# A change to a kernel

A Trainium2 kernel in raw Bass. Each change is traced through the code before it is run; then its result is given, and at the end why.

## The inputs

From the reference program:

~~~python
kernel_name = 'mk_adaln_d1_jaxref_r4_69b49a'
~~~

The reference program's inputs, by name, type and shape:

~~~text
L0_attn_out: float32 [4, 2048, 256]
L0_attn_Ww: float32 [256, 256]
L0_attn_Wr: float32 [256, 256]
L0_attn_decay: float32 [4]
L0_attn_log_alpha: float32 [4]
L0_ffn_w1_w: float32 [1024, 256]
L0_ffn_w1_s: float32 [1024]
L0_ffn_w2_w: float32 [1024, 256]
L0_ffn_w2_s: float32 [1024]
L0_ffn_h1_w: float32 [1024, 1024]
L0_ffn_h1_s: float32 [1024]
L0_ffn_h2_w: float32 [1024, 1024]
L0_ffn_h2_s: float32 [1024]
L0_ffn_w3_w: float32 [256, 1024]
L0_ffn_w3_s: float32 [256]
L0_c: float32 [4, 256]
L0_wmod: float32 [256, 1536]
~~~

## The kernel

This version passes the check below. Parts that the changes do not touch are left out, as marked.

~~~python
from contextlib import ExitStack
import numpy as np
import concourse.bass as bass
from concourse import mybir
F32 = mybir.dt.float32
F32R = mybir.dt.float32r
I32 = mybir.dt.int32
U16 = mybir.dt.uint16
ACT = mybir.ActivationFunctionType
ALU = mybir.AluOpType
AX = mybir.AxisListType
P = 128
B, T, D = 4, 2048, 256
H, DH, C = 4, 64, 64
HID = 1024
KT = D // P
HK = HID // P
NB = B // 2
NP = NB * (H // 2)
STEPS = T // C
TOK = NB * P
HB = C // 2
SB = 8
FS = SB - 1
MASKS = 3
PASS = 12
EPS = 1e-5
# ... lines 28 to 31 left out
BLOCKS = BLK_W3 + HK * KT
SLOT = 8
SLOTS = BLOCKS // SLOT
UNIT_SLOTS = 2
CO_E, CO_DIST, CO_ID = 0, 1, 2
CO_FIRST = CO_ID + P
CO_EYE = CO_FIRST
CO_SUB = CO_EYE + SB
CO_MASK = CO_SUB + HB // SB
CO_BLK = CO_MASK + MASKS * C
CO_UP = CO_BLK + 2
CO_TURN = CO_UP + C
CO_ROW = CO_TURN + P
CO_N = CO_ROW + P
CHECKS = {0: (0,), 1: (1,), 2: (2, 3, 4, 5, 6), 3: (7, 8, 9), 4: (10,)}
ROUNDS_ACT = {2: (7,)} | {3 + k: (8 + k,) for k in range(8)}
ROUNDS_POOL = {0: (0, 1, 2, 3), 1: (4, 5, 6)} | {3 + k: (16 + k,) for k in range(6)}
def constants():
    c = np.zeros((P, CO_N), np.float32)
    p = np.arange(P)[:, None]
    j, i = p % C, np.arange(C)[None, :]
    c[:, CO_ID:CO_ID + P] = np.eye(P)
    c[:, CO_EYE:CO_EYE + SB] = j % SB == np.arange(SB)[None, :]
    c[:, CO_SUB:CO_SUB + HB // SB] = j % HB // SB == np.arange(HB // SB)[None, :]
    c[:, CO_MASK:CO_MASK + C] = (j // SB == i // SB) & (j > i)
    c[:, CO_MASK + C:CO_MASK + 2 * C] = (j // HB == i // HB) & (j // SB > i // SB)
    c[:, CO_MASK + 2 * C:CO_MASK + 3 * C] = (j >= HB) & (i < HB)
    c[:, CO_BLK:CO_BLK + 2] = j // HB == np.arange(2)[None, :]
    c[:, CO_UP:CO_UP + C] = i > j
    c[:, CO_DIST] = np.abs(p[:, 0] - (C - 1))
    c[:, CO_TURN:CO_TURN + P] = (p // C == p.T // C) & (j + j.T == C - 1)
    c[C - 1, CO_ROW:CO_ROW + P] = 1.0
    c[:, CO_E] = np.e
    return c
def half(k):
    return slice(C * k, C * k + C)
def adaln_block(nc, x, wts, wv, wr, wmod, cT, scales, s3, decay, const, out):
    with ExitStack() as ctx:
        def sb(name, shape, dt=F32, c=ctx):
            return c.enter_context(nc.sbuf_tensor(name, [P] + list(shape), dt))
        def sem(name):
            return ctx.enter_context(nc.semaphore(name))
        def sems(name, n):
            return [sem(f"{name}{i}") for i in range(n)]
        main(nc, ctx, sb, sem, sems, x, wts, wv, wr, wmod, cT, scales, s3, decay, const, out)
def main(nc, ctx, sb, sem, sems, x, wts, wv, wr, wmod, cT, scales, s3, decay, const, out):
    pow_dram = nc.dram_tensor("decay_powers", (H, P), F32, kind="Internal").ap()
    duo = [ctx.enter_context(nc.psum_tensor(f"duo{i}", [P, 2, 512], F32)) for i in range(2)]
    solo = [ctx.enter_context(nc.psum_tensor(f"solo{i}", [P, 512], F32)) for i in range(2)]
    mlp = [ctx.enter_context(nc.psum_tensor(f"mlp{i}", [P, 512], F32)) for i in range(2)]
# ... lines 82 to 91 left out
    cb1 = sb("cb1", [KT, B])
    sbm = sb("sbm", [KT, B])
# ... lines 94 to 100 left out
    state = sb("state", [NP, 2, DH])
# ... lines 102 to 107 left out
    NPAIR = H // 2
    DEC_PAIR, DEC_ALL, DEC_ALPHA = slice(0, NPAIR), slice(NPAIR, NPAIR + H), slice(NPAIR + H, NPAIR + H + 2 * NPAIR)
# ... lines 110 to 130 left out
    wmod_in, hi_in = sems("wmod_in", 2), sems("hi_in", SLOTS // UNIT_SLOTS)
# ... lines 132 to 134 left out
    rounded, checked, flag_col, flag_row, flag_set = sems("rounded", 2), sem("checked"), sem("flag_col"), sem("flag_row"), sem("flag_set")
    spread_done, mod_full, gates_spread, col_full = (sem(k) for k in (
        "spread_done", "mod_full", "gates_spread", "col_full"))
    shift_ready, gates_ready, cols_ready, near_tables, tables_ready, heads_ready, wr_ready = (sem(k) for k in (
        "shift_ready", "gates_ready", "cols_ready", "near_tables", "tables_ready", "heads_ready", "wr_ready"))
# ... lines 140 to 154 left out
    gram = sb("gram", [2, NP, C])
    intra = [sb(f"intra{i}", [2, NP, C]) for i in range(2)]
    rg = sb("rg", [NP, 2, C])
    near, cross, far = (sb(k, [2, NP, C]) for k in ("near", "cross", "far"))
# ... lines 159 to 178 left out
    h2 = sb("h2", [KT, NB, P])
# ... lines 180 to 188 left out
    ss_floor, rinv_ready, r_ready, gah_ready, base_ready = (sem(k) for k in (
        "ss_floor", "rinv_ready", "r_ready", "gah_ready", "base_ready"))
# ... lines 191 to 206 left out
    ln2_stats, ln2_mv, ln2_ve, ln2_rstd, xn2_ready = (sem(k) for k in (
        "ln2_stats", "ln2_mv", "ln2_ve", "ln2_rstd", "xn2_ready"))
    h2T_full, h2_ready, xh_ready, xl_ready = sem("h2T_full"), sem("h2_ready"), sem("xh_ready"), sem("xl_ready")
# ... lines 210 to 216 left out
    layers = [(name, m, 0) for name in ("l1", "l2", "l3") for m in range(HK)]
    late = [("l3", m, 0) for m in range(HK)]
    def listed(first, columns, between):
        items = list(first)
        for item in columns:
            items += [item] + between.get(item[:2], [])
        return items
# ... lines 224 to 234 left out
        ("l2", 1): [("keys", 0, 0)],
        ("l2", 2): [("join", 0, 0), ("square", 0, 2)],
        ("l2", 3): [("length", 0, 2)],
        ("l2", 4): [("n", 3, 1), ("state", 0, 0)],
        ("l2", 5): [("unit", 0, 2)],
        ("l2", 6): [("attn_out", 0, 0), ("residual", 0, 2)],
    })
    alone = [(*item, 0) if len(item) == 2 else item for item in (
        ("check", 0), ("ready", 0), ("start", 0), ("spread", 0), ("tables", 0), ("gram", 0), ("heads", 0), ("check", 1), ("values", 0), ("gates", 0),
        ("intra", 0), ("fs", 0), ("fs", 1), ("fs", 2), ("fs", 3), ("expand", 0), ("far", 0), ("stats", 0, 1), ("check", 2), ("residual", 0), ("n", 1), ("norm", 0, 1),
        ("n", 2), ("heads", 1), ("square", 0, 1), ("n", 3), ("length", 0, 1), ("wr", 0), ("round", 0), ("keys", 0), ("solve", 0), ("unit", 0, 1), ("start", 0, 1),
        ("solve", 1), ("gram", 1, 1), ("check", 3), ("state", 0), ("fs", 0, 1), ("fs", 1, 1), ("rg", 0, 1), ("round", 1), ("attn_out", 0),
        ("values", 0, 1), ("check", 4), ("pred", 0, 1), ("inter", 0, 1))]
    opening = [(*item, 0) for item in (
        ("norm2", 0), ("residual", 0), ("flag", 0), ("turn", 0), ("flag", 1), ("ln2", 0), ("ln2", 1), ("u", 0), ("intra", 0), ("fs", 2),
        ("parts", 0), ("fs", 3), ("round", 2), ("silu", 0))]
    second = listed([], layers[:2 * HK], {
        ("l1", 0): [("expand", 0, 0), ("far", 0, 0)],
        ("l1", 2): [("n", 1, 0)],
        ("l1", 4): [("n", 2, 0)],
        ("l1", 7): [("n", 3, 0), ("stats", 0, 1)],
        ("l2", 0): [("round", 3, 0), ("norm", 0, 1)],
        ("l2", 1): [("round", 4, 0), ("keys", 0, 0), ("solve", 0, 0), ("square", 0, 1)],
        ("l2", 2): [("round", 5, 0), ("length", 0, 1)],
        ("l2", 3): [("round", 6, 0), ("solve", 1, 0), ("unit", 0, 1)],
        ("l2", 4): [("round", 7, 0), ("state", 0, 0)],
        ("l2", 5): [("round", 8, 0), ("start", 0, 1)],
        ("l2", 6): [("round", 9, 0), ("attn_out", 0, 0), ("residual", 0, 1)],
        ("l2", 7): [("round", 10, 0), ("values", 0, 1), ("gram", 0, 1), ("intra", 0, 1)],
    })
    third = listed([("rg", 0, 0)], late + layers[:2 * HK], {
        ("l3", 0): [("norm2", 0, 0), ("fs", 0, 0)],
        ("l3", 1): [("pred", 0, 0), ("inter", 0, 0), ("turn", 0, 0), ("u", 0, 0), ("fs", 1, 0)],
        ("l3", 2): [("fs", 2, 0), ("stats", 0, 1)],
        ("l3", 3): [("fs", 3, 0)],
        ("l3", 4): [("ln2", 0, 0), ("expand", 0, 0), ("norm", 0, 1)],
        ("l3", 5): [("ln2", 1, 0)],
        ("l3", 6): [("n", 1, 0), ("far", 0, 0), ("residual", 0, 1), ("square", 0, 1)],
        ("l3", 7): [("parts", 0, 0), ("silu", 0, 0), ("length", 0, 1), ("n", 2, 0), ("y", 0, 0), ("unit", 0, 1), ("y", 1, 0), ("n", 3, 0)],
        ("l1", 0): [("start", 0, 1)],
        ("l1", 2): [("gram", 0, 1), ("intra", 0, 1)],
        ("l1", 4): [("fs", 0, 1)],
        ("l1", 5): [("fs", 1, 1)],
# ... lines 278 to 288 left out
    def low_halves(words):
        return words.bitcast(U16).rearrange("p (n two) -> p two n", two=2)[:, 0, :]
# ... lines 291 to 303 left out
    def of_step(name, k, n):
        return n - 1 if name == "l3" else n
    def begun(n, items):
        if items is mixed:
            return min(n + 2, STEPS) if isinstance(n, int) else n + 2
        return 3 if items is third else n + 1
    def first_step(step):
        step(0, 0, alone)
        step(1, 1, opening)
    def run(eng, step):
        step(1, 1, second)
        step(2, 0, third)
        passes = (STEPS - 5) // PASS
        with nc.Fori(0, passes, engines=(eng.engine,), hint_back_edge=True) as i:
            for j in range(PASS):
                step(PASS * i + 3 + j, (3 + j) % 2, mixed)
        for n in range(3 + PASS * passes, STEPS + 2):
            step(n, n % 2, mixed)
    def after(eng, semaphore, value):
        if not isinstance(value, int) or value > 0:
            eng.wait_ge(semaphore, value)
    def tokens(dram, c, t):
        rows = slice(t * C, (t + 1) * C) if isinstance(t, int) else bass.ds(t * C, C)
        return dram[c::2, rows, :].rearrange("b p d -> p b d")
    def second_one(a):
        return isinstance(a, int) and a == 1
    def x_of(a):
        return y if second_one(a) else xin
    def h_of(a):
        return x1[1] if second_one(a) else h
    def turned_h(a):
        return mlp[0][:] if second_one(a) else duo[0][:, 0, :]
    def turned_r(a):
        return mlp[1][:] if second_one(a) else duo[0][:, 1, :]
    def grams(a, e):
        bank = mlp[e] if second_one(a) else duo[1][:, e, :]
        return bank[:, 0:NP * (C + 1)].rearrange("p (q n) -> p q n", n=C + 1)
    gated = [mlp[0], mlp[1], solo[0]]
    def nth(n, k):
        return HK * n - (HK - 1 - k)
# ... lines 344 to 346 left out
    def quarter(c, i):
        return slice(C * c + HB * i, C * c + HB * i + HB)
    def of_head(ap):
        return ap.rearrange("p (k n) -> p k n", n=HB)
    pair_of = [(b, hp) for b in range(NB) for hp in range(H // 2)]
    UNITS = 3 * HK + 2 * NB
    unit = {key[:2]: u for u, key in enumerate(layers)} | {("y", b): 3 * HK + 2 * b for b in range(NB)}
    def units_done(m, u):
        return UNITS * m - (UNITS - 1 - u)
    def store_last(eng, c):
        for b in range(NB):
            eng.wait_ge(y_last[b], 1)
            eng.dma_start(tokens(out, c, STEPS - 1)[:, b:b + 1, :], y[half(c), b:b + 1, :]).then_inc(y_out, 16)
    with nc.Block() as block:
        @block.sync
        def _(sp):
            def load(parts):
                for dst, blk, count in parts:
                    sp.dma_start(w_full[:, dst:dst + count, :],
                                 wts[blk // SLOT].rearrange("p (b n) -> p b n", n=P)[:, blk % SLOT:blk % SLOT + count, :]).then_inc(w_in, 32 // len(parts))
# ... lines 367 to 379 left out
            def load_late(m):
                for k in range(HK):
                    if k == 0:
                        sp.wait_ge(l_full[1], nth(m, HK - 1))
                    else:
                        sp.wait_ge(l_full[2], nth(m, k - 1))
                    load([(0, BLK_H2 + HK * k, HK)])
            def load_last(m):
                for k in range(NB):
                    if k == 0:
                        sp.wait_ge(l_full[2], nth(m, HK - 1))
                    else:
                        sp.wait_ge(y_full[k - 1], m)
                    load([(0, BLK_W3, SLOT)])
                    sp.wait_ge(y_half[k], m)
                    load([(0, BLK_W3 + SLOT, SLOT)])
            def program(general):
                run(sp, lambda *args: step(general, *args))
            def keys(p):
                kg_rows = kg[p][:].rearrange("p (b q) e d -> p b (q e d)", b=NB)
                for c in range(2):
                    sp.dma_start(kg_rows[C * c + 1:C * c + C], r[C * c:C * c + C - 1]).then_inc(keys_in, 16)
                    sp.dma_start(kg_rows[C * c:C * c + 1], last[C * c:C * c + 1]).then_inc(keys_in, 16)
            def last_token(n):
                sp.wait_ge(keys_in, 64 * (n + 1))
                for c in range(2):
                    sp.dma_start(last[C * c:C * c + 1], r[C * c + C - 1:C * c + C]).then_inc(last_in, 16)
            def load_tokens(t):
                for c in range(2):
                    sp.dma_start(xin[half(c)], tokens(x, c, t)).then_inc(x_in, 16)
            def attention(a, p):
                sp.wait_ge(base_ready, a + 1)
                if not isinstance(a, int) or a + 1 < STEPS:
                    load_tokens(a + 1)
                sp.wait_ge(r_ready, a + 1)
                keys(p)
                last_token(a)
# ... lines 417 to 433 left out
                    load_layers(n)
                if items is second:
                    attention(n + 1, 1 - g)
            sp.dma_start(dec[:], decay).then_inc(decay_in, 16)
            sp.dma_start(con[:, 0:CO_FIRST], const[:, 0:CO_FIRST]).then_inc(first_in, 16)
            load_tokens(0)
            sp.dma_start(con[:, CO_FIRST:CO_N], const[:, CO_FIRST:CO_N]).then_inc(const_in, 16)
            sp.wait_ge(wmod_in[1], 16)
            for i in range(SLOTS // UNIT_SLOTS):
                if i >= 2:
                    sp.wait_ge(hi_in[i - 2], 16 * UNIT_SLOTS)
                if i == 2:
                    sp.wait_ge(pow_in, 32)
                for u in range(UNIT_SLOTS * i, UNIT_SLOTS * (i + 1)):
                    sp.dma_start(w_raw[:, SLOT * u:SLOT * (u + 1), :].rearrange("p b n -> p (b n)"), wts[u]).then_inc(hi_in[i], 16)
                if i == 1:
                    for c in range(2):
                        sp.dma_start(y[half(c)], tokens(x, c, 1)).then_inc(x_next, 16)
                if i == 2:
                    sp.wait_ge(cleared, 1)
                    sp.wait_ge(r_ready, 1)
                    keys(0)
                if i == 4:
                    last_token(0)
            sp.wait_ge(base_ready, 1)
            load_tokens(2)
            sp.wait_ge(r_ready, 2)
            keys(1)
            last_token(1)
            sp.wait_ge(flag_set, 1)
            any_bits = sp.value_load(flag_i[0:1, 0:1], min_val=0, max_val=1)
            with sp.If(any_bits > 0):
# ... lines 466 to 470 left out
        def _(pool):
            def rsqrt(dst, src, done):
                pool.tensor_tensor(dst[:], src[:], minus_half[:, 0:src.shape[1]], ALU.pow).then_inc(done, 1)
            def stats(a):
                pool.wait_ge(ln1_ve, a + 1)
                rsqrt(rstd1, ve1, ln1_rstd)
            def length(a):
                pool.wait_ge(ss_floor, a + 1)
                rsqrt(rinv, ssm, rinv_ready)
            def masked(dst, mask, e):
                return pool.tensor_tensor(dst[:, e].rearrange("p (b q) n -> p b (q n)", b=NB),
                                          gram[:, e].rearrange("p (b q) n -> p b (q n)", b=NB),
                                          level_mask[:, mask, e].rearrange("p q n -> p (q n)").unsqueeze(1).to_broadcast([P, NB, P]), ALU.mult)
            def step(n, g, items):
                def part(name, k, a, p):
                    now = a + 1
                    if name == "round":
                        for u in ROUNDS_POOL.get(k, ()):
                            slot = slice(SLOT * u, SLOT * (u + 1))
                            pool.wait_ge(checked, u // UNIT_SLOTS + 1)
                            pool.tensor_copy(w_hi[:, slot, :], w_raw[:, slot, :]).then_inc(rounded[1], 1)
                    if name == "ready":
                        pool.wait_ge(near_tables, 1)
                    if name == "stats":
                        stats(a)
                    if name == "length":
                        length(a)
                    if name == "residual":
                        if items is alone:
                            pool.wait_ge(gates_ready, NB)
                        if items is opening:
                            pool.wait_ge(xn2_ready, n)
                        pool.wait_ge(h_ready, now)
                        after(pool, x1_ready, a - 1)
                        pool.tensor_tensor(base[p][:], h_of(a)[:], ga, ALU.mult).then_inc(gah_ready, 1)
                        pool.wait_ge(gah_ready, now)
                        pool.tensor_tensor(base[p][:], x_of(a)[:], base[p][:], ALU.add).then_inc(base_ready, 1)
                    if name == "rg":
                        if items is alone:
                            pool.wait_ge(heads_ready, 1)
                        pool.wait_ge(rT_ready, now)
                        pool.tensor_tensor(rg[:].rearrange("p (b q) c n -> p b (q c) n", b=NB),
                                           rT[p][:].rearrange("p (b q) c n -> p b (q c) n", b=NB)[:, :, :, 1:C + 1],
                                           head_decay[:].rearrange("p q c n -> p (q c) n").unsqueeze(1).to_broadcast([P, NB, H, C]),
                                           ALU.mult).then_inc(rg_ready, 1)
                    if name == "gram":
                        for e in range(2):
# ... lines 518 to 533 left out
                    if name == "inter":
                        pool.wait_ge(inter_full, a)
                        by_head = state[:].rearrange("p (b q) c d -> p b q (c d)", b=NB)
                        pool.tensor_tensor(by_head, by_head, chunk_decay[:].unsqueeze(1).unsqueeze(3).to_broadcast([P, NB, H // 2, 2 * DH]),
                                           ALU.mult).then_inc(state_decayed, 1)
                    if name == "attn_out":
                        pool.wait_ge(ln2_ve, now)
# ... lines 541 to 543 left out
            pool.wait_ge(first_in, 16)
            pool.tensor_scalar(edec[:, 0:NPAIR + H], dec[:, 0:NPAIR + H], -1.0, None, ALU.mult).then_inc(pool_done, 1)
            pool.tensor_copy(edec[:, DEC_ALPHA], dec[:, DEC_ALPHA]).then_inc(pool_done, 1)
            pool.memset(chunk_decay[:], float(C)).then_inc(pool_done, 1)
# ... lines 548 to 563 left out
        def _(act):
            def block_diagonal(a):
                act.wait_ge(inv_t_ready[1], a + 1)
                after(act, own_full, a)
                after(act, mi_full, a)
                for i in range(2):
                    ins = act.activation(diag[:, :, HB * i:HB * (i + 1)], inv8_t[:], ACT.Copy, scale=con[:, CO_BLK + i:CO_BLK + i + 1])
                ins.then_inc(diag_ready, 1)
            def new_values(a):
                act.wait_ge(vn_full, a + 1)
                act.copy(vn[:].rearrange("p q e n -> p (q e n)"), solo[1][:]).then_inc(vn_ready, 1)
            def step(n, g, items):
                def part(name, k, a, p):
                    now = a + 1
                    if name == "check":
                        for i in CHECKS[k]:
                            act.wait_ge(hi_in[i], 16 * UNIT_SLOTS)
                            after(act, checked, i)
                            words = w_raw[:, UNIT_SLOTS * SLOT * i:UNIT_SLOTS * SLOT * (i + 1), :].rearrange("p b n -> p (b n)")
                            act.activation(low_bits[:], low_halves(words), ACT.Copy, accum_out=slot_low[:, i:i + 1]).then_inc(checked, 1)
                    if name == "round":
                        for u in ROUNDS_ACT.get(k, ()):
                            slot = slice(SLOT * u, SLOT * (u + 1))
                            act.wait_ge(checked, u // UNIT_SLOTS + 1)
                            act.copy(w_hi[:, slot, :], w_raw[:, slot, :]).then_inc(rounded[0], 1)
                    if name == "spread":
                        act.wait_ge(gate_done, 5)
                        act.copy(gate_cols[:].rearrange("p g k b n -> p (g k b) n"),
                                 gate_col[:].rearrange("p g k b -> p (g k b)").unsqueeze(2).to_broadcast([P, 2 * KT * B, C])).then_inc(gates_wide, 1)
                    if name == "gates":
                        for b in range(NB):
                            act.wait_ge(gates_spread, b + 1)
                            act.copy(mods[:, b, 2:4, :], mlp[b][:].rearrange("p (k d) -> p k d", k=2)).then_inc(gates_ready, 1)
                        act.wait_ge(cols_ready, 1)
                        act.wait_ge(small_in, 6 * 16)
                    if name == "start":
                        act.wait_ge(hT_full, now)
                        act.copy(hT[:].rearrange("p k b n -> p (k b n)"), turned_h(a)).then_inc(hT_ready, 1)
                    if name == "values":
                        act.wait_ge(v_full, now)
                        act.copy(v[p][:].rearrange("p b n -> p (b n)"), solo[0][:]).then_inc(v_ready, 1)
                    if name == "gram":
                        act.wait_ge(gram_full, now)
                        after(act, far_ready, a)
                        for e in range(2):
                            act.copy(gram[:, e], grams(a, e)[:, :, 0:C]).then_inc(gram_ready[e], 1)
                    if name == "inter":
                        act.wait_ge(inter_full, a)
# ... lines 612 to 614 left out
                    if name == "lead" or name == "solve" and k == 0:
                        act.wait_ge(own_full, now)
                        for c in range(2):
                            ins = act.copy(vn[quarter(c, 0)].rearrange("p q e n -> p (q e n)"), solo[1][quarter(c, 0), :])
                        ins.then_inc(own_ready, 1)
                        act.wait_ge(mi_full, now)
                        act.activation(mi[:].rearrange("p k n -> p (k n)"), duo[0][:, 1, 2 * NP * HB:4 * NP * HB], ACT.Copy, scale=-1.0).then_inc(mi_ready, 1)
                    if name == "join" or name == "solve" and k == 1:
                        new_values(a)
                    if name == "ln2":
                        if k == 0:
                            act.wait_ge(h2T_full, n)
                        for b in range(B):
                            cols = slice(k * TOK + b * C, k * TOK + b * C + C)
                            ins = act.activation(h2[:].rearrange("p k b n -> p (k b n)")[:, cols], solo[1][:, cols], ACT.Identity,
                                                 bias=sbm[:, k, b:b + 1], scale=cb1[:, k, b:b + 1])
                        ins.then_inc(h2_ready, 1)
                    if name == "silu":
                        after(act, silu_loaded, n - 1)
# ... lines 634 to 643 left out
                    if name in ("l2", "l3"):
# ... lines 645 to 651 left out
                        act.activation(full[k % 2][:], mlp[k % 2][:, 0:TOK], ACT.Gelu, scale=s)
                        act.activation(act_hi[layer % 2][:, k, :], mlp[k % 2][:, 0:TOK], ACT.Gelu, scale=s).then_inc(l_act[layer], 1)
                walk(part, n, g, items)
            act.dma_start(cT_sb[:], cT).then_inc(c_in, 16)
            for i, cols in enumerate((slice(0, 2 * D), slice(2 * D, 6 * D))):
                act.dma_start(wmod_sb[:, :, cols], wmod[:, :, cols]).then_inc(wmod_in[i], 16)
            for dst, src in ((s3_sb[:], s3), (scale_sb[:], scales), (wv_sb[:], wv), (wr_sb[:], wr), (wr_turned[half(0)], wr[half(1)]), (wr_turned[half(1)], wr[half(0)])):
                act.dma_start(dst, src).then_inc(small_in, 16)
# ... lines 660 to 676 left out
        def _(dve):
            def norm_stats(src, st, mv, ve, count, stats_done, mv_done, ve_done):
                for b in range(NB):
                    ins = dve.bn_stats(st[:, b, :], src[:, b, :])
                ins.then_inc(stats_done, 1)
                dve.wait_ge(const_in, 16)
                dve.wait_ge(stats_done, count)
                for b in range(NB):
                    ins = dve.bn_aggr(mv[:, b, :], st[:, b, :])
                ins.then_inc(mv_done, 1)
                dve.wait_ge(mv_done, count)
                dve.tensor_scalar(ve[:], mv[:, :, 1], EPS, None, ALU.add).then_inc(ve_done, 1)
# ... lines 689 to 720 left out
            def first_part(a):
                dve.wait_ge(first_full, a + 1)
                dve.transpose(square_t[:].rearrange("p k n -> p (k n)"), duo[1][:, 0, 0:2 * NP * HB]).then_inc(square_ready, 1)
                dve.tensor_tensor(first_two[:], inv, of_head(duo[1][:, 0, 2 * NP * HB:4 * NP * HB]), ALU.subtract).then_inc(first_ready, 1)
            def step_part(a):
                dve.wait_ge(step_full, a + 1)
                dve.tensor_copy(step_n.rearrange("p k n -> p (k n)"), duo[0][:, 0, 0:2 * NP * HB]).then_inc(step_ready, 1)
                dve.wait_ge(step_ready, a + 1)
                dve.transpose(step_nt[:].rearrange("p k n -> p (k n)"), step_n.rearrange("p k n -> p (k n)")).then_inc(step_t_ready, 1)
            def step(n, g, items):
                def low_part(layer, k):
                    dve.tensor_tensor(act_lo[layer % 2][:, k, :], full[k % 2][:], act_hi[layer % 2][:, k, :].bitcast(F32),
                                      ALU.subtract).then_inc(l_ready[layer], 1)
                def part(name, k, a, p):
# ... lines 735 to 781 left out
                    if name == "fs" and k > 0:
                        for j in (2 * k - 1, 2 * k):
# ... lines 784 to 786 left out
                            dve.wait_ge(term_ready[j - 1], 2 * now - 1)
                            dve.tensor_tensor(sub_term[:], sub_row[:], low[:, :, j:j + 1].to_broadcast([P, 2 * NP, SB]), ALU.mult).then_inc(term_ready[j - 1], 1)
                            dve.wait_ge(term_ready[j - 1], 2 * now)
                            dve.tensor_tensor(sub[:], sub[:], sub_term[:], ALU.subtract).then_inc(sub_ready[j], 1)
                    if name == "expand":
                        dve.wait_ge(sub_ready[FS - 1], now)
                        dve.tensor_tensor(inv.rearrange("p k (a n) -> p k a n", n=SB), sub[:].unsqueeze(2).to_broadcast([P, 2 * NP, HB // SB, SB]),
                                          con[:, CO_SUB:CO_SUB + HB // SB].unsqueeze(1).unsqueeze(3).to_broadcast([P, 2 * NP, HB // SB, SB]),
                                          ALU.mult).then_inc(inv_ready[0], 1)
                        dve.wait_ge(inv_ready[0], now)
                        after(dve, diag_ready, a)
# ... lines 798 to 806 left out
                    if name == "n" and k == 3:
                        dve.wait_ge(rest_full, now)
                        dve.tensor_tensor(inv, first_two[:], of_head(duo[1][:, 1, 0:2 * NP * HB]), ALU.add).then_inc(inv_ready[1], 1)
                        dve.wait_ge(inv_ready[1], now)
                        dve.transpose(inv8_t[:].rearrange("p k n -> p (k n)"), inv.rearrange("p k n -> p (k n)")).then_inc(inv_t_ready[1], 1)
                    if name == "state":
# ... lines 813 to 820 left out
                        else:
                            dve.wait_ge(o_state_ready, a)
                            dve.tensor_tensor(o, o, outputs, ALU.add).then_inc(oT_ready, 1)
                            dve.wait_ge(state_decayed, a)
                            dve.tensor_tensor(s, s, change, ALU.add).then_inc(state_ready, 1)
                    if name == "attn_out":
                        xo = x1[g]
                        dve.wait_ge(base_ready, now)
                        dve.wait_ge(ao_full, now)
                        dve.tensor_tensor(xo[:], duo[1][:, 0, :].rearrange("p (b n) -> p b n", b=NB),
                                          ga, ALU.mult).then_inc(ao_scaled, 1)
                        dve.wait_ge(ao_scaled, now)
                        dve.tensor_tensor(xo[:], xo[:], base[p][:], ALU.add).then_inc(x1_ready, 1)
                        dve.wait_ge(x1_ready, now)
                        norm_stats(xo, st2, mv2, ve2, now, ln2_stats, ln2_mv, ln2_ve)
                    if name == "norm2":
                        dve.wait_ge(ln2_rstd, n)
                        for b in range(NB):
                            ins = dve.scalar_tensor_tensor(xn2[:, b, :], x1[1 - g][:, b, :], mv2[:, b, 0:1], rstd2[:, b:b + 1].to_broadcast([P, D]),
                                                           ALU.subtract, ALU.mult)
                        ins.then_inc(xn2_ready, 1)
                    if name == "parts":
                        dve.wait_ge(h2_ready, KT * n)
                        flat = h2[:].rearrange("p k b n -> p k (b n)")
                        dve.tensor_copy(xh[:], flat).then_inc(xh_ready, 1)
                        dve.wait_ge(xh_ready, n)
                        dve.tensor_tensor(xl[:], flat, xh[:].bitcast(F32), ALU.subtract).then_inc(xl_ready, 1)
                    if name == "l1":
                        dve.wait_ge(l_act[0], nth(n, k))
                        if k >= 3:
                            dve.wait_ge(l_ready[0], nth(n, k - 3))
                        up, s = gated[k % 3][:, TOK:2 * TOK], scale_sb[:, 1, k:k + 1]
                        dve.scalar_tensor_tensor(full[k % 3][:], up, s, gate[k % 2][:], ALU.mult, ALU.mult).then_inc(prod_ready, 1)
                    if name in ("l2", "l3"):
                        layer, m = (1 if name == "l2" else 2), of_step(name, k, n)
                        dve.wait_ge(l_act[layer], nth(m, k))
                        low_part(layer, k)
                    if name == "y":
                        m = n - 1
                        dve.wait_ge(y_full[k], m)
                        if k == 0:
                            after(dve, y_out, 32 * (m - 1))
                        dve.tensor_tensor(y[:, k, :], mlp[k][:, 0:D], gbs[:, k, :], ALU.mult).then_inc(y_mid[k], 1)
                        dve.wait_ge(y_mid[k], m)
                        ins = dve.tensor_tensor(y[:, k, :], y[:, k, :], x1[g][:, k, :], ALU.add)
# ... lines 866 to 870 left out
            def tables():
# ... lines 872 to 882 left out
                ins.then_inc(tables_ready, 1)
            def heads():
                dve.wait_ge(pow_full, 2)
                for e in range(2):
                    for c in range(2):
                        row_pow = solo[1][half(e), e * NPAIR * C:(e + 1) * NPAIR * C].rearrange("p (q n) -> p q n", n=C)
                        ins = dve.tensor_copy(head_decay[half(e), :, c, :], row_pow)
                ins.then_inc(heads_ready, 1)
            def flag(k):
                if k == 0:
                    dve.wait_ge(checked, SLOTS // UNIT_SLOTS)
                    dve.tensor_reduce(any_low[:], slot_low[:], AX.X, ALU.max).then_inc(flag_col, 1)
                if k == 1:
                    dve.wait_ge(flag_row, 1)
                    dve.tensor_reduce(row_low[0:1, :], duo[1][0:1, 1, 0:P], AX.X, ALU.max).then_inc(flag_col, 1)
                    dve.wait_ge(flag_col, 2)
                    dve.tensor_scalar(flag_i[0:1, :], row_low[0:1, :], 0.0, None, ALU.is_gt).then_inc(flag_set, 1)
            def columns():
                dve.wait_ge(col_full, 1)
                for k in range(KT):
                    dve.tensor_copy(sbm[:, k, :], mlp[0][:, B * k:B * k + B])
                    ins = dve.tensor_scalar(cb1[:, k, :], mlp[0][:, B * (KT + k):B * (KT + k + 1)], 1.0, None, ALU.add)
                ins.then_inc(cols_ready, 1)
# ... lines 906 to 940 left out
        def _(pe):
            def program(general):
                run(pe, lambda *args: step(general, *args))
            def first_term(m, e, q, c, i):
                rows = quarter(c, i)
                return pe.matmul(of_head(duo[0][rows, 0, 0:2 * NP * HB])[:, m, :], inv8_t[rows, m, :], cross[rows, e, q, HB * i:HB * (i + 1)], start=True, stop=True)
            def square_and_term(m, rows):
                return pe.matmul(duo[1][rows, 0, :].rearrange("p (t k n) -> p t k n", t=2, n=HB)[:, :, m, :], step_nt[rows, m, :],
                                 step_and_inv[rows, :, m, :], start=True, stop=True)
            def inner(m, e, q, c):
                return pe.matmul(of_head(duo[0][quarter(c, 0), 1, 2 * NP * HB:4 * NP * HB])[:, m, :], far[quarter(c, 1), e, q, 0:HB],
                                 diag[quarter(c, 1), m, HB:C], start=True, stop=True)
            def own(p, m, e, q, rows, cols, closes):
                b, hp = pair_of[q]
                hd = 2 * hp + e
                return pe.matmul(solo[1][rows, q * P + DH * e:q * P + DH * e + DH], diag[rows, m, cols],
                                 v[p][rows, b, hd * DH:(hd + 1) * DH], start=m == 0, stop=closes)
            def corner(m, e, q, c):
                return pe.matmul(solo[1][quarter(c, 1), q * P + DH * e:q * P + DH * e + DH], mi[quarter(c, 0), m, :],
                                 vn[quarter(c, 0), q, e, :], start=False, stop=m == 2 * NP - 1)
            def step(general, n, g, items):
                def weights_in(m, u):
                    pe.wait_ge(w_in, 32 * units_done(m, u))
                def product(dst, w, parts, is_first, is_last):
                    for i, part in enumerate(parts):
                        general_ops = (w[1], part.bitcast(F32)) if general else (w[0], part)
                        mm = pe.matmul(dst, *general_ops, start=is_first and i == 0, stop=is_last and i == 1)
                    return mm
                def layer(name, k):
                    bank = gated[k % 3] if name == "l1" else mlp[k % 2]
                    m = of_step(name, k, n)
                    if name == "l1":
                        if k == 2:
                            pe.wait_ge(v_ready, begun(n, items))
                        if k == 0:
                            if items is second:
                                pe.wait_ge(rounded[1], 4)
                                pe.wait_ge(intra_ready, n + 1)
                            pe.wait_ge(xl_ready, n)
                            after(pe, y_mid[0], n - 1)
                        if k == 1:
# ... lines 982 to 991 left out
                    if name in ("l2", "l3"):
                        i = 1 if name == "l2" else 2
                        hi, lo = act_hi[(i - 1) % 2], act_lo[(i - 1) % 2]
                        w = (BLK_H1 if i == 1 else BLK_H2) + HK * k
                        if k < 2:
                            pe.wait_ge(prod_ready if i == 1 else l_act[i - 1], nth(m, HK - 2 + k))
                        if k >= 2:
                            pe.wait_ge(l_act[i], nth(m, k - 2))
                        if general:
                            weights_in(m, unit[name, k])
                        if items is second:
                            if k < 3:
                                pe.wait_ge(rounded[1], 5 + k)
                            else:
                                pe.wait_ge(rounded[0], k - 2)
                        if i == 2 and isinstance(n, int) and n == 2:
                            if k < 4:
                                pe.wait_ge(rounded[0], 6 + k)
                            else:
                                pe.wait_ge(rounded[1], 4 + k)
                        for j in range(HK):
                            if k == 0:
                                pe.wait_ge(l_ready[i - 1], nth(m, j))
                            mm = product(bank[:, 0:TOK], (w_hi[:, w + j, :], w_full[:, j, :]), (hi[:, j, :], lo[:, j, :]), j == 0, j == HK - 1)
                        mm.then_inc(l_full[i], 1)
                def last_layer(k, first_time, js):
                    m = n - 1
                    hi, lo = act_hi[0], act_lo[0]
                    rows = slice(k * P, (k + 1) * P)
                    if k == 0 and js[0] == 0:
                        pe.wait_ge(l_act[2], nth(m, HK - 2))
                        if items is third:
                            pe.wait_ge(rounded[1], 13)
                    if k == 1 and js[0] == 0:
                        pe.wait_ge(l_act[2], nth(m, HK - 1))
                    for j in js:
                        if first_time:
                            pe.wait_ge(l_ready[2], nth(m, j))
                        u, first = unit["y", k] + j // (HK // 2), KT * (j % (HK // 2))
                        if general and first == 0:
                            weights_in(m, u)
                        w3 = w_hi[:, BLK_W3 + KT * j:BLK_W3 + KT * (j + 1), :].rearrange("p a n -> p (a n)")
# ... lines 1034 to 1041 left out
                def part(name, k, a, p):
# ... lines 1043 to 1053 left out
                    if name == "gates":
                        pe.wait_ge(cols_ready, 1)
                        pe.wait_ge(gates_wide, 1)
                        for b in range(NB):
# ... lines 1058 to 1065 left out
                    if name == "tables":
                        pe.wait_ge(pow_in, 32)
                        pe.wait_ge(const_in, 16)
                        flat = hank[:].rearrange("p h n -> p (h n)")
                        pe.matmul(solo[0][:, 0:H * C], con[:, CO_TURN:CO_TURN + P], flat, start=True, stop=True).then_inc(pow_full, 1)
                    if name == "heads" and k == 0:
                        flat = hank[:].rearrange("p h n -> p (h n)")
                        pe.matmul(solo[1][:, 0:H * C], con[:, CO_ROW:CO_ROW + P], flat, start=True, stop=True).then_inc(pow_full, 1)
                    if name == "start":
                        pe.wait_ge(h_ready, now)
# ... lines 1076 to 1083 left out
                        mm.then_inc(hT_full, 1)
                        pe.wait_ge(r_ready, now)
                        for q, (b, hp) in enumerate(pair_of):
                            mm = pe.transpose(in_r[:, q * P:(q + 1) * P], r[:, b, hp * P:(hp + 1) * P], ident)
# ... lines 1088 to 1237 left out
            def shift(b):
                for k in range(KT):
                    mm = pe.matmul(duo[1][:, b, :], scB[:, k, 2 * b:2 * b + 2, :].rearrange("p b n -> p (b n)"), wmod_sb[:, k, 0:2 * D],
                                   start=k == 0, stop=k == KT - 1)
                mm.then_inc(mod_full, 1)
# ... lines 1243 to 1261 left out
INPUTS = ("x", "wts", "wv", "wr", "wmod", "cT", "scales", "s3", "decay", "const")
def kernel(**inputs):
# ... lines 1264 to 1266 left out
    def turned(w):
        o, i = w.shape
        return w.reshape(o // P, P, i // P, P).transpose(3, 0, 2, 1).reshape(P, -1, P)
# ... lines 1270 to 1288 left out
    aps = [nc.dram_tensor(f"in_{k}", arrays[k].shape, F32, kind="ExternalInput").ap() for k in INPUTS]
    out = nc.dram_tensor("out_y", (B, T, D), F32, kind="ExternalOutput").ap()
# ... lines 1291 to 1294 left out
~~~

## The check

Each version is built for the chip and then run in the instruction-level simulator with its race detector on. The run must end, and the outputs must be finite and agree with the reference within bounds. A version can fail by a data race, a semaphore race, a deadlock, NaN or inf, wrong values, a read of memory that it has not written, or a refusal by the build. The simulator fills memory that was never written with NaN and refuses most reads of bytes that still belong to an earlier tile.

## Change 1, to the kernel above

~~~diff
--- before.py
+++ after.py
@@ -43,9 +43,9 @@
 CO_TURN = CO_UP + C
 CO_ROW = CO_TURN + P
 CO_N = CO_ROW + P
-CHECKS = {0: (0,), 1: (1,), 2: (2, 3, 4, 5, 6), 3: (7, 8, 9), 4: (10,)}
-ROUNDS_ACT = {2: (7,)} | {3 + k: (8 + k,) for k in range(8)}
-ROUNDS_POOL = {0: (0, 1, 2, 3), 1: (4, 5, 6)} | {3 + k: (16 + k,) for k in range(6)}
+CHECKS = {0: (0,), 1: (1,), 2: (2, 3, 4, 5, 6), 3: (7,), 4: (8, 9, 10)}
+ROUNDS_ACT = {2: (4, 5)} | {3 + k: (6 + k,) for k in range(11)}
+ROUNDS_POOL = {0: (0, 2), 1: (1, 3)} | {5 + k: (17 + k,) for k in range(5)}
 def constants():
     c = np.zeros((P, CO_N), np.float32)
     p = np.arange(P)[:, None]
@@ -241,13 +241,13 @@
     })
     alone = [(*item, 0) if len(item) == 2 else item for item in (
         ("check", 0), ("ready", 0), ("start", 0), ("spread", 0), ("tables", 0), ("gram", 0), ("heads", 0), ("check", 1), ("values", 0), ("gates", 0),
-        ("intra", 0), ("fs", 0), ("fs", 1), ("fs", 2), ("fs", 3), ("expand", 0), ("far", 0), ("stats", 0, 1), ("check", 2), ("residual", 0), ("n", 1), ("norm", 0, 1),
-        ("n", 2), ("heads", 1), ("square", 0, 1), ("n", 3), ("length", 0, 1), ("wr", 0), ("round", 0), ("keys", 0), ("solve", 0), ("unit", 0, 1), ("start", 0, 1),
-        ("solve", 1), ("gram", 1, 1), ("check", 3), ("state", 0), ("fs", 0, 1), ("fs", 1, 1), ("rg", 0, 1), ("round", 1), ("attn_out", 0),
-        ("values", 0, 1), ("check", 4), ("pred", 0, 1), ("inter", 0, 1))]
+        ("intra", 0), ("fs", 0), ("fs", 1), ("fs", 2), ("fs", 3), ("expand", 0), ("far", 0), ("stats", 0, 1), ("check", 2), ("n", 1), ("norm", 0, 1),
+        ("n", 2), ("n", 3), ("heads", 1), ("round", 0), ("square", 0, 1), ("length", 0, 1), ("check", 3), ("solve", 0), ("unit", 0, 1), ("wr", 0), ("keys", 0),
+        ("solve", 1), ("start", 0, 1), ("round", 1), ("residual", 0), ("state", 0), ("gram", 1, 1), ("fs", 0, 1), ("rg", 0, 1), ("check", 4), ("attn_out", 0),
+        ("values", 0, 1), ("pred", 0, 1), ("inter", 0, 1))]
     opening = [(*item, 0) for item in (
-        ("norm2", 0), ("residual", 0), ("flag", 0), ("turn", 0), ("flag", 1), ("ln2", 0), ("ln2", 1), ("u", 0), ("intra", 0), ("fs", 2),
-        ("parts", 0), ("fs", 3), ("round", 2), ("silu", 0))]
+        ("flag", 0), ("norm2", 0), ("flag", 1), ("turn", 0), ("ln2", 0), ("ln2", 1), ("parts", 0), ("residual", 0), ("u", 0), ("intra", 0), ("fs", 1), ("fs", 2),
+        ("fs", 3), ("round", 2), ("silu", 0))]
     second = listed([], layers[:2 * HK], {
         ("l1", 0): [("expand", 0, 0), ("far", 0, 0)],
         ("l1", 2): [("n", 1, 0)],
@@ -259,13 +259,13 @@
         ("l2", 3): [("round", 6, 0), ("solve", 1, 0), ("unit", 0, 1)],
         ("l2", 4): [("round", 7, 0), ("state", 0, 0)],
         ("l2", 5): [("round", 8, 0), ("start", 0, 1)],
-        ("l2", 6): [("round", 9, 0), ("attn_out", 0, 0), ("residual", 0, 1)],
+        ("l2", 6): [("rg", 0, 1), ("round", 9, 0), ("attn_out", 0, 0), ("residual", 0, 1)],
         ("l2", 7): [("round", 10, 0), ("values", 0, 1), ("gram", 0, 1), ("intra", 0, 1)],
     })
-    third = listed([("rg", 0, 0)], late + layers[:2 * HK], {
-        ("l3", 0): [("norm2", 0, 0), ("fs", 0, 0)],
-        ("l3", 1): [("pred", 0, 0), ("inter", 0, 0), ("turn", 0, 0), ("u", 0, 0), ("fs", 1, 0)],
-        ("l3", 2): [("fs", 2, 0), ("stats", 0, 1)],
+    third = listed([], late + layers[:2 * HK], {
+        ("l3", 0): [("round", 11, 0), ("norm2", 0, 0), ("fs", 0, 0)],
+        ("l3", 1): [("round", 12, 0), ("pred", 0, 0), ("inter", 0, 0), ("turn", 0, 0), ("u", 0, 0), ("fs", 1, 0)],
+        ("l3", 2): [("round", 13, 0), ("fs", 2, 0), ("stats", 0, 1)],
         ("l3", 3): [("fs", 3, 0)],
         ("l3", 4): [("ln2", 0, 0), ("expand", 0, 0), ("norm", 0, 1)],
         ("l3", 5): [("ln2", 1, 0)],
@@ -440,11 +440,11 @@
             sp.dma_start(con[:, CO_FIRST:CO_N], const[:, CO_FIRST:CO_N]).then_inc(const_in, 16)
             sp.wait_ge(wmod_in[1], 16)
             for i in range(SLOTS // UNIT_SLOTS):
-                if i >= 2:
-                    sp.wait_ge(hi_in[i - 2], 16 * UNIT_SLOTS)
                 if i == 2:
                     sp.wait_ge(pow_in, 32)
                 for u in range(UNIT_SLOTS * i, UNIT_SLOTS * (i + 1)):
+                    if u >= 4:
+                        sp.wait_ge(hi_in[(u - 4) // UNIT_SLOTS], 16 * ((u - 4) % UNIT_SLOTS + 1))
                     sp.dma_start(w_raw[:, SLOT * u:SLOT * (u + 1), :].rearrange("p b n -> p (b n)"), wts[u]).then_inc(hi_in[i], 16)
                 if i == 1:
                     for c in range(2):
@@ -498,8 +498,10 @@
                     if name == "residual":
                         if items is alone:
                             pool.wait_ge(gates_ready, NB)
+                        if items is alone:
+                            pool.wait_ge(r_ready, 2)
                         if items is opening:
-                            pool.wait_ge(xn2_ready, n)
+                            pool.wait_ge(xl_ready, n)
                         pool.wait_ge(h_ready, now)
                         after(pool, x1_ready, a - 1)
                         pool.tensor_tensor(base[p][:], h_of(a)[:], ga, ALU.mult).then_inc(gah_ready, 1)
@@ -621,7 +623,7 @@
                         act.activation(mi[:].rearrange("p k n -> p (k n)"), duo[0][:, 1, 2 * NP * HB:4 * NP * HB], ACT.Copy, scale=-1.0).then_inc(mi_ready, 1)
                     if name == "join" or name == "solve" and k == 1:
                         new_values(a)
-                    if name == "ln2":
+                    if name == "ln2" and not (items is opening and k == 1):
                         if k == 0:
                             act.wait_ge(h2T_full, n)
                         for b in range(B):
@@ -839,6 +841,14 @@
                             ins = dve.scalar_tensor_tensor(xn2[:, b, :], x1[1 - g][:, b, :], mv2[:, b, 0:1], rstd2[:, b:b + 1].to_broadcast([P, D]),
                                                            ALU.subtract, ALU.mult)
                         ins.then_inc(xn2_ready, 1)
+                    if name == "ln2" and items is opening and k == 1:
+                        dve.wait_ge(h2T_full, n)
+                        dve.wait_ge(cols_ready, 1)
+                        for b in range(B):
+                            cols = slice(k * TOK + b * C, k * TOK + b * C + C)
+                            ins = dve.tensor_scalar(h2[:].rearrange("p k b n -> p (k b n)")[:, cols], solo[1][:, cols], cb1[:, k, b:b + 1], sbm[:, k, b:b + 1],
+                                                    ALU.mult, ALU.add)
+                        ins.then_inc(h2_ready, 1)
                     if name == "parts":
                         dve.wait_ge(h2_ready, KT * n)
                         flat = h2[:].rearrange("p k b n -> p k (b n)")
@@ -1000,15 +1010,12 @@
                         if general:
                             weights_in(m, unit[name, k])
                         if items is second:
-                            if k < 3:
-                                pe.wait_ge(rounded[1], 5 + k)
+                            pe.wait_ge(rounded[0], k + 1)
+                        if i == 2 and isinstance(n, int) and n == 2:
+                            if k < 5:
+                                pe.wait_ge(rounded[0], 9 + k)
                             else:
-                                pe.wait_ge(rounded[0], k - 2)
-                        if i == 2 and isinstance(n, int) and n == 2:
-                            if k < 4:
-                                pe.wait_ge(rounded[0], 6 + k)
-                            else:
-                                pe.wait_ge(rounded[1], 4 + k)
+                                pe.wait_ge(rounded[1], k)
                         for j in range(HK):
                             if k == 0:
                                 pe.wait_ge(l_ready[i - 1], nth(m, j))
@@ -1021,7 +1028,7 @@
                     if k == 0 and js[0] == 0:
                         pe.wait_ge(l_act[2], nth(m, HK - 2))
                         if items is third:
-                            pe.wait_ge(rounded[1], 13)
+                            pe.wait_ge(rounded[1], 9)
                     if k == 1 and js[0] == 0:
                         pe.wait_ge(l_act[2], nth(m, HK - 1))
                     for j in js:
~~~

### Trace

1. The hunks in order.
 - Tables: `CHECKS`, `ROUNDS_ACT` and `ROUNDS_POOL` are redealt (`w_raw` to `w_hi`, `checked`, `rounded[0..1]`).
 - `alone` is reordered: `("n", 3)` now precedes `("heads", 1)`, `residual` is later, and `fs` 1 of the second chunk leaves.
 - `opening` is reordered: `flag` first, `fs` 1 added.
 - `second` gains `("rg", 0, 1)`; `third` loses `rg` and gains rounds 11 to 13.
 - Sync queue: the wait on `hi_in[i - 2]` for 32 becomes a wait per slot, on `hi_in[(u-4)//2]` for 16 or 32.
 - Pool `residual`: adds `r_ready >= 2`, and replaces `xn2_ready` by `xl_ready`.
 - `ln2` k=1 in `opening` moves from the Scalar to the Vector engine (`solo[1]`, `h2`, `h2_ready`).
 - PE waits on `rounded` are renumbered in l2, l3 and the last layer.

2. Do the rounding counts match? On the Scalar side slots 4, 5 (round 2), then 6 to 16 (rounds 3 to 13) give `rounded[0]` = 1 for slot 4 up to 13 for slot 16. On Pool the order 0, 2, 1, 3 gives 4, and 17 to 21 give 5 to 9. With 22 slots of 8 blocks, l1 takes slots 0-3, l2 takes 4-11, l3 takes 12-19, and the last layer takes 20-21. PE l2 k waits `rounded[0] >= k+1`: k=0 is slot 4, k=7 is slot 11 at 8. l3 k=0 waits 9 (slot 12), k=4 waits 13 (slot 16), k=5 waits `rounded[1] >= 5` (slot 17), k=7 waits 7. The last layer waits 9. Every count closes.

3. Can these rounds deadlock? l2 k=2 needs slot 6, round 3, listed after l2 0; PE at k=2 already waits `l_act[1]` for k=0. l2 7 needs round 8, after l2 5. l3 2 needs round 11, after l3 0; l3 4 needs round 13, after l3 2. Each producer lies no later than the activation already required. No cycle follows.

4. Does Pool's `r_ready >= 2` in `alone` close a cycle? The second `r` comes from `unit (0,1)`, listed before `residual`; its Pool part `length (0,1)` is also earlier. The sync queue issues `keys(0)` and `last_token(0)` within the slot loop, before `sp.wait_ge(base_ready, 1)`. So `r` for chunk 1 does not need `base_ready`. In `opening`, `xl_ready >= 1` comes from `parts`, which needs no `base` of chunk 1 in the printed lines. No cycle.

5. Does the early `rg` overwrite a value still in use? It waits `rT_ready >= 3`. That comes after PE's transposes of `start` for chunk 2, and `inter` for chunk 1 is earlier in the PE list. The Trainium skill's TensorE page states that matmuls start and complete in program order, so the old `rg` has been read. `start` at l2 5 precedes `rg` at l2 6, so the wait can be met.

6. The slot loop: what can meet the new wait? At i=0 the queue issues u=0 and u=1, both `.then_inc(hi_in[0], 16)`. At i=1 it issues nothing until u=4, where i=2. This needs a correction: u=2 and u=3 go out at i=1 without waits, both on `hi_in[1]`; then u=4 executes `sp.wait_ge(hi_in[0], 16)`. At that point u=0 and u=1 may both be in flight, and their total is 32. The Trainium skill's DMA page says a DMA's 16 increments come from up to 16 engines finishing independently, and that two DMAs in flight sharing a semaphore can fill each other's count, so 16 may be a mixture, such as 9 from u=0 and 7 from u=1. Completion is not FIFO per issuing engine.

7. Is there a line that orders u=1 after u=0? Nothing printed stands between them: the only wait at i=0 is the earlier `wmod_in[1]`. The old line waited for `16 * UNIT_SLOTS`, the full total, which only all increments can reach. For u=6 the new wait is `hi_in[1] >= 16` with u=2 and u=3 on that semaphore; the same occurs at u=8 on `hi_in[2]`, up to u=20 on `hi_in[8]`. Odd u waits for 32 and is unambiguous.

8. Does that partial count endanger data? Each u has its own `w_raw` range, and `check` still waits for 32, so the bytes are safe. The value met is nevertheless one that different increments can supply. The slot loads have a semaphore per pair, and every old wait on one took the full total.

9. The `ln2` split. For n=1 the Scalar engine reads `solo[1][:, 0:256]` after `h2T_full >= 1`; the Vector engine reads `solo[1][:, 256:512]` after `h2T_full >= 1` and `cols_ready >= 1`. `solo[1]` is 512 fp32, which is 2048 bytes, one bank. Neither waits on the other. The PSUM page says two engines' reads of one bank and quadrant collide even at disjoint columns. `h2_ready >= 2` needs both increments, so that count itself is sound. The tensor_scalar operands are [P,1] scalars of one dtype, legal from PSUM.

10. `heads` after `n 3`. `heads` reads `solo[1]` on the Vector engine. Previously it preceded `inv_t_ready[1]`, so `diag_ready` implied those reads were issued earlier than the transpose. Now `block_diagonal` can be satisfied first, and `own` writes `solo[1]` with `start=m == 0`. Whether PE waits `heads_ready` in `solve` lies in the omitted part of `part`, so this stays a suspicion.

11. The moved flag work waits for `checked` at 11, and all eleven checks are in `alone` on the Scalar engine, so the count is reached. PE's flag bank wait is in left-out lines.

12. Ranking. The earliest fault is the wait for 16 on `hi_in[0]` at u=4, in the prologue, with two unordered DMA increments behind it; it exists on every schedule in which both are outstanding, and no line removes that possibility. The unordered two-engine read of `solo[1]` comes later, in `opening`, and would be a bank conflict; the `heads` reorder is less certain. The forecast is a semaphore race, with a data race as the next likely result.

Verdict before the run: it fails with a semaphore race (chance of passing: 14 in 100).

### Result

The version failed with a semaphore race.

~~~text
SemaphoreRace: SP (I-66) waits for semaphore $109 hi_in0 >= 16, which can be met by SP (I-58) (incremented it to 16) and also by SP (I-59) (incremented it to 32): on hardware the wait may pass after either.
~~~

## Trying a fix

Steps 6 and 7 found it: I-66 is slot 4's `hi_in0 >= 16`; I-58 and I-59 load slots 0 and 1. Every even slot from 4 to 20 repeats it. The wait must take the pair's full 32; changing its count keeps the other users of `hi_in` valid.

~~~diff
--- before.py
+++ after.py
@@ -445,5 +445,5 @@
                 for u in range(UNIT_SLOTS * i, UNIT_SLOTS * (i + 1)):
                     if u >= 4:
-                        sp.wait_ge(hi_in[(u - 4) // UNIT_SLOTS], 16 * ((u - 4) % UNIT_SLOTS + 1))
+                        sp.wait_ge(hi_in[(u - 4) // UNIT_SLOTS], 16 * UNIT_SLOTS)
                     sp.dma_start(w_raw[:, SLOT * u:SLOT * (u + 1), :].rearrange("p b n -> p (b n)"), wts[u]).then_inc(hi_in[i], 16)
                 if i == 1:
~~~

Both loads of a pair are needed for 32, so neither alone can meet any slot wait, and both were issued two pairs earlier, so no cycle arises. No semaphore or memory is added. The remaining risk is a fault hidden behind this one: `heads` reading `solo[1]` after `("n", 3)` with PE's `own` writes likely not held back, or the two-engine read of `solo[1]` in `ln2`. That risk is considerable. Chance of passing: 66 in 100.

The patched version failed with a data race.

~~~text
PsumBankConflict: PSUM bank conflict (core 0): DVE READ(solo1) and the earlier Activation READ(solo1) both use PSUM bank 5, partitions 0-31, and nothing orders them: the earlier instruction is Activation instruction #49 and engine DVE is only synchronized with Activation instructions through #43. Two engines may not access one 2048-byte PSUM bank within the same 32-partition quadrant at the same time, reads included and whether or not their bytes overlap (here partitions 0-127 on Activation and 0-127 on DVE): the bank is one single-ported RAM per partition and the hardware does not arbitrate. On trn2 the NEFF runs to completion and NRT reports TRAINIUM_NC_ERROR_TYPE_PSUM_COLLISION (NRT_EXEC_COMPLETED_WITH_ERR, code 1004), a colliding read can return corrupted data and a colliding Activation or DVE write is mostly dropped; measured for every pairing of a PE write, an Activation read or write and a DVE read or write in one block, clean across quadrants and across banks. Order the two with a semaphore wait, or put them on different banks. (neuron-cc's scheduler fences such pairs, in a p
~~~

### A second try, on top of the first

The first fault is gone; the slot waits pass, and a fault it hid now shows. The message, cut at its end, says that DVE reads `solo1` while nothing orders it after Activation #49, which read bank 5 on partitions 0-127. DVE is synchronized only through #43. In `opening`, Activation runs `ln2` k=0 and the changed lines run k=1 on DVE. Both wait for `h2T_full`, neither for the other, and their column halves share one 2048-byte bank. The DVE copies in `heads` start from 64 partitions each, so they do not match the message. The DVE branch must wait for Activation's last k=0 read. That read carries the increment of `h2_ready` to 1, so DVE can wait for `KT * n - 1`. The engine move stays.

~~~diff
--- before.py
+++ after.py
@@ -844,4 +844,5 @@
                     if name == "ln2" and items is opening and k == 1:
                         dve.wait_ge(h2T_full, n)
+                        dve.wait_ge(h2_ready, KT * n - 1)
                         dve.wait_ge(cols_ready, 1)
                         for b in range(B):
~~~

At n=1 the new wait is for 1, supplied by Activation's k=0 part, whose printed lines need nothing from DVE's k=1 part. DVE then raises the count to 2, so the increments are ordered and `parts` still waits for 2. No printed cycle arises. The remaining risk is a later fault from the reordered lists or a left-out PE wait. The run has already reached `ln2` without a report on `heads`, which lowers that concern. Chance of passing: 77 in 100.

The patched version passed the check.

The wait for 32 was first run alone, and the bank conflict was then reported; the wait on `h2_ready` was not run without it, and the patched version was not run on a chip. Each copy in `heads` covers 64 partitions, and those of e=0 start at partition 0; it is their extent, not their start, that differs from the message's 0-127. "The wait must take the pair's full 32" is too strong: a semaphore per slot, if that many more were free in this kernel, would keep the pacing by slot, which this patch gives up, making the odd slots' waits redundant. The second wait gives up the overlap of the two `ln2` reads; placing the halves in separate banks would keep it, but the printed PSUM tensors already take all eight banks, so another of them would have to be free at that point.

## Why change 1 failed

The first fault is the message's: the wait for 16 on `hi_in0` can be met by slot 0's load or by slot 1's. The increments of each are ordered neither after the wait nor after those of the other. The DMA page gives the reason: a transfer's 16 increments come from engines that finish independently, so two transfers in flight can fill each other's count. Before the change, every slot wait took the pair's whole total.

On a chip this wait, as printed, only paces issue: each u has its own `w_raw` range, and `check` still waits for 32. An early pass would only issue u=4 sooner, so the printed lines show no harm.

The second fault has the PSUM page's rule: two engines may not use one bank and quadrant at the same time, reads and disjoint columns included. Before the change, both halves of `ln2` were read by the Scalar engine, whose queue is in order. A wait on `h2T_full` by each engine orders each after PE, but not one after the other.

The trace in hindsight. Steps 6 and 7 decided the first failure. Step 8's view that the bytes stay safe agrees with the printed code. Step 6 first says that nothing goes out at i=1 before u=4, which is false, and corrects itself at once. Step 3 says that each producer lies no later than the activation already required, which is false: round 8, for one, is listed after l2 5, the activation that PE awaits at l2 7. It is listed before l2 6, so no cycle follows from that. Step 9 found the second fault, which the second run reported once the first was mended, and step 12 ranked the two in the order in which they appeared. Step 10's suspicion rested on left-out lines; the patched version keeps `heads` after `("n", 3)` and passed, so the check found no race there. Step 2's split of slots among layers leans on block constants that are left out, and step 11's flag bank wait is left out too.

To carry over. When a wait on a semaphore shared by two unordered DMAs is lowered from the full total to a part of it, check whether either DMA's increments could meet it. When work moves to another engine, check that the two engines' uses of one PSUM bank in one quadrant are still ordered, reads included.
